# A change to a kernel

A Trainium2 kernel in raw Bass. Each change is traced through the code before it is run; then its result is given, and at the end why.

## The inputs

The reference program's inputs, by name, type and shape:

~~~text
x: float32 [2, 128, 256]
ctx_1024: float32 [2, 2048, 128]
mask_BxS2_bf1: bool [2, 2048]
L0_xattn_Wq: float32 [256, 2048]
L0_xattn_Wk: float32 [128, 1024]
L0_xattn_Wv: float32 [128, 1024]
L0_xattn_Wo: float32 [2048, 256]
L0_attn_w_qkv: float32 [256, 768]
L0_attn_w_out: float32 [256, 256]
L0_attn_q_gain: float32 [16]
L0_ffn_router_weight: float32 [8, 256]
L0_ffn_router_bias: float32 [8]
L0_ffn_gate_up_proj: float32 [8, 256, 512]
L0_ffn_gate_up_proj_bias: float32 [8, 512]
L0_ffn_down_proj: float32 [8, 256, 256]
L0_ffn_down_proj_bias: float32 [8, 256]
~~~

## The kernel

This version passes the check below. Parts that the changes do not touch are left out, as marked.

~~~python
import concourse.bass as bass
from concourse import mybir
from contextlib import ExitStack
import math
def perceiver_block(nc, x, ctx, mask, Wq, Wk, Wv, Wo, w_qkv, w_out, q_gain, router_w, router_b,
                    gate_up, gate_up_bias, down, down_bias, rope, out):
    f32, f32r, bf16, u8 = mybir.dt.float32, mybir.dt.float32r, mybir.dt.bfloat16, mybir.dt.uint8
    ALU, ACT, AX = mybir.AluOpType, mybir.ActivationFunctionType, mybir.AxisListType
    P = 128
    B, T, D = x.shape
    KEYS, DV = ctx.shape[1], ctx.shape[2]
    DC = D // P
    H = Wq.shape[1] // P
    G = Wk.shape[1] // P
    KB = KEYS // P
    PAIRS = B * G
    SH = 16
    SD = D // SH
    E, TWO_I = gate_up.shape[0], gate_up.shape[2]
    IC = TWO_I // 2 // P
    SCALE = 1.0 / math.sqrt(P)
    MASKED = 3.0e38
    CAUSAL = -3.0e38
    LN_EPS, UNIT_EPS = 1e-5, 1e-6
    ALPHA, LIMIT = 1.702, 7.0
    es = ExitStack()
    with es:
        at = {"next": (nc.sbuf_base + 63) // 64 * 64}
        def size(dt):
            return {f32: 4, f32r: 4, bf16: 2, u8: 1}[dt]
        def sb(name, shape, dt, over=None):
            n = size(dt)
            for s in shape[1:]:
                n *= s
            n = (n + 31) // 32 * 32
            if over is None:
                offset = at["next"]
                at["next"] += n
            else:
                offset = over["next"]
                over["next"] += n
                assert over["next"] <= over["end"], name
            return nc.alloc_sbuf_tensor_at(name, shape, dt, offset=offset)
        def region(nbytes):
            start = at["next"]
            at["next"] += nbytes
            return lambda skip=0: {"next": start + skip, "end": start + nbytes}
        def sem(name):
            return es.enter_context(nc.semaphore(name))
# ... lines 50 to 54 left out
        att_acc = sb("att_acc", [P, B, 2, D], f32)
        w_qkv_s = sb("w_qkv_s", [P, DC, 3 * D], f32)
        w_out_s = sb("w_out_s", [P, DC, D], f32)
        gain_b = sb("gain_b", [P, SH], f32)
        rope_s = sb("rope_s", [P, 2, SD], f32)
        router_wT = sb("router_wT", [P, DC, E], f32)
        router_bb = sb("router_bb", [P, E], f32)
        gu_biasT = sb("gu_biasT", [P, IC, 2, E], f32)
        down_b = sb("down_b", [E, D], f32)
        causal = sb("causal", [P, P], f32)
        lower = sb("lower", [P, E, E], f32)
        minus_half = sb("minus_half", [P, 2 * SH], f32)
        ln_st = sb("ln_st", [P, 3, B, 6], f32)
        ln_mv = sb("ln_mv", [P, 3, B, 2], f32)
        ln_ve = sb("ln_ve", [P, 3, B], f32)
        ln_rs = sb("ln_rs", [P, 3, B], f32)
        row_max = sb("row_max", [P, 2, 8], f32)
        neg_max = sb("neg_max", [P, 2, 2], f32)
        row_sum = sb("row_sum", [P, 2, 4], f32)
        head_sum = sb("head_sum", [P, 2, 2], f32)
        head_inv = sb("head_inv", [P, 2, 2], f32)
        q_pair = sb("q_pair", [P, 2 * P], f32)
        u_s = sb("u_s", [P, 2 * P], f32)
# ... lines 78 to 118 left out
        EA, DA = 3, 2
# ... lines 120 to 132 left out
        part = KB * P * 4
        def per_row(name, shape, dt, piece, skip):
            out_ = []
            for b in range(B):
                o = r_ctx((2 * piece + b) * part + skip)
                out_.append(sb(f"{name}{b}", [P] + shape, dt, o))
                assert o["next"] <= r_ctx()["next"] + (2 * piece + b + 1) * part, name
            return out_
# ... lines 141 to 143 left out
        h1 = per_row("h1", [D], f32, 0, 7168)
        sq = per_row("sq", [2 * D], f32, 1, 0)
        res = per_row("res", [D], f32, 1, 0)
        hT1 = per_row("hT1", [DC * P], f32, 1, 2048)
# ... lines 148 to 151 left out
        yT = per_row("yT", [DC * P], f32, 1, 7168)
        sm1 = per_row("sm1", [SH, P], f32, 2, 0)
        p1T = per_row("p1T", [2, 4, P], f32, 3, 0)
        x1 = per_row("x1", [D], f32, 3, 4096)
        x2 = per_row("x2", [D], f32, 3, 5120)
        hT2 = per_row("hT2", [DC, T], f32, 3, 6144)
# ... lines 158 to 160 left out
        norm_s = per_row("norm_s", [4, 2 * SH], f32, 0, 7168)
# ... lines 162 to 164 left out
        gap = per_row("gap", [4], f32, 1, 1088)
        rank = per_row("rank", [E], f32, 1, 1120)
# ... lines 167 to 169 left out
        ps = es.enter_context(nc.psum_tensor("ps", [P, 8 * 512], f32))
        def bank(k, n=512):
            return ps[:, 512 * k:512 * k + n]
# ... lines 173 to 185 left out
        u_ready, u_copied, proj_ready, proj_added = sem("u_ready"), sem("u_copied"), sem("proj_ready"), sem("proj_added")
        sums_ready, inv_ready = sem("sums_ready"), sem("inv_ready")
# ... lines 188 to 192 left out
        def engines_of(task):
            kind, n = task
            if kind == "ctx":
                return ("act", "dve")
            if kind == "wp":
                return ("act",) if n % 2 else ("dve",)
            return ("act",) if kind in on_act else ("dve",)
        def evacuated(task):
            e = engines_of(task)[-1]
            upto = prep[:prep.index(task) + 1]
            return (prep_act if e == "act" else prep_dve), sum(e in engines_of(t) for t in upto)
        n_act = sum("act" in engines_of(t) for t in prep)
        n_dve = sum("dve" in engines_of(t) for t in prep)
        def pair_loop(eng, body):
            body(0, 0)
            body(1, 1)
            with eng.Fori(1, G // 2) as two:
                body(two * 2, 2)
                body(two * 2 + 1, 3)
            for m in range(G, PAIRS + 2):
                body(m, m)
        def wait_above(eng, s, value, at_value):
            if at_value > 0:
                eng.wait_ge(s, value)
        def live(p):
            return 0 <= p < PAIRS
        def norm_count(n, b):
            return b if n == 0 else B + 2 * b + n - 1
        def norm_stats(dve, n, b, src):
            k = norm_count(n, b)
            dve.bn_stats(ln_st[:, n, b, :], src).then_inc(ln_stat, 1)
            dve.wait_ge(ln_stat, k + 1)
            dve.bn_aggr(ln_mv[:, n, b, :], ln_st[:, n, b, :]).then_inc(ln_aggr, 1)
            dve.wait_ge(ln_aggr, k + 1)
            dve.tensor_scalar(ln_ve[:, n, b:b + 1], ln_mv[:, n, b, 1:2], LN_EPS, None, ALU.add).then_inc(ln_var, 1)
        def norm_root(pool, n, b):
            k = norm_count(n, b)
            pool.wait_ge(ln_var, k + 1)
            pool.tensor_tensor(ln_rs[:, n, b:b + 1], ln_ve[:, n, b:b + 1], minus_half[:, 0:1], ALU.pow).then_inc(ln_rstd, 1)
        def norm_apply(dve, n, b, src, dst):
            k = norm_count(n, b)
            dve.wait_ge(ln_rstd, k + 1)
            dve.tensor_scalar(dst, src, ln_mv[:, n, b, 0:1], ln_rs[:, n, b:b + 1], ALU.subtract, ALU.mult).then_inc(ln_out, 1)
        s_ = {name: sem(name) for name in (
            "qkz_clear", "norm_sums", "norm_inv", "up_min", "up_ready", "qk_pe", "squares", "self_nb",
            "self_exp", "self_pT", "self_y", "pT_act", "gap", "gap_exp", "gate_min", "tanh_ready",
            "res_added", "att_sum", "x1_ready", "norm_a", "norm_gain", "normed", "rotated", "qk_final",
            "self_scores", "self_max", "pT_dve", "self_inv", "y_ready", "self_proj", "x2_ready",
            "router_ready", "lg", "top", "cmp", "before", "above", "ranked", "gap_one", "second", "gap_inv",
            "both", "gates_ready", "gatesT", "gatesT_copied", "bias_ready", "res_init", "gu_pe", "glu",
            "down_ready", "act_ready", "hT1_pe", "hT1_ready", "v_pe", "v_ready", "qkTa_ready", "qkTb_ready",
            "yT_pe", "yT_ready", "hT2_pe", "hT2_ready", "qkTa_pe", "qkTb_pe",)}.__getitem__
        A_BANK, B_BANK = 2, 3
        def run_steps(eng, step, steps):
            for name, n in steps:
                step(eng, name, n)
        SELF = ["x1", "h1", "hT1", "qk", "v", "gain", "unit", "rope", "qkTa", "qkTb", "S0", "S1", "S2", "S3",
                "T0", "T1", "Y0", "T2", "Y1", "T3", "Y2", "Y3", "y", "yT", "proj", "h2", "hT2", "router", "rank", "weigh",
                "gT", "bias"]
        SELF_0 = [(name, 0) for name in SELF]
        BESIDE = {}
        for n, step in enumerate(SELF_0):
            BESIDE[G + 2 + n // 8, n % 8] = [step]
        TAIL = [(name, 1) if isinstance(name, str) else ("expert", name) for name in (
            "x1", "h1", 0, "hT1", "qk", 1, "v", "gain", "unit", "rope", 2, "qkTa", "qkTb", "S0", 3, "S1", "S2", "S3", 4,
            "T0", "T1", "Y0", "T2", 5, "Y1", "T3", "Y2", "Y3", 6, "y", "yT", 7, "proj", "h2", "hT2", "router", 8, "rank",
            "weigh", "gT", 9, "bias", 10, 11, 12, 13, 14, 15, 16, 17)]
        def pool_step(pool, name, b):
            if name == "x1":
                pool.wait_ge(proj_added, G * (b + 1))
                pool.memset(qkz[b][:, :, :], 0.0).then_inc(s_("qkz_clear"), 1)
                norm_root(pool, 1, b)
            elif name == "qk":
                pool.wait_ge(s_("norm_sums"), b + 1)
                pool.tensor_tensor(norm_s[b][:, 2, :], norm_s[b][:, 1, :], minus_half[:, :], ALU.pow).then_inc(s_("norm_inv"), 1)
            elif name == "proj":
                norm_root(pool, 2, b)
            elif name == "expert" and b < B * E:
                pool.wait_ge(s_("up_min"), b + 1)
                pool.tensor_scalar(up_1[:, b % 2, :], up_c[:, b % 2, :], -LIMIT, 1.0, ALU.max, ALU.add).then_inc(s_("up_ready"), 1)
        def act_step(act, name, b):
            def copy_out(wait_for, dst, src, done):
                act.wait_ge(s_(wait_for), b + 1)
                act.activation(dst, src, ACT.Copy).then_inc(s_(done), 1)
            if name == "hT1":
                copy_out("hT1_pe", hT1[b][:, :], bank(A_BANK, DC * P), "hT1_ready")
            elif name == "qk":
                act.wait_ge(s_("qk_pe"), b + 1)
                act.activation(sq[b][:, :], bank(B_BANK), ACT.Square).then_inc(s_("squares"), 1)
            elif name == "v":
                copy_out("v_pe", v1[b][:, :], bank(A_BANK, D), "v_ready")
# ... lines 284 to 287 left out
            elif name[0] == "S":
                g = int(name[1])
                act.wait_ge(s_("self_nb"), 4 * b + g + 1)
                for n in range(4 * g, 4 * g + 4):
                    last = act.activation(sm1[b][:, n, :], sm1[b][:, n, :], ACT.Exp, bias=stat_s[:, b, 1, n:n + 1],
                                          accum_out=stat_s[:, b, 2, n:n + 1])
                last.then_inc(s_("self_exp"), 1)
            elif name in ("T0", "T2"):
                g = int(name[1])
                act.wait_ge(s_("self_pT"), 4 * b + g + 1)
                if g == 2:
                    act.wait_ge(s_("self_y"), 4 * b + 1)
                act.activation(p1T[b][:, 0, :, :], bank(A_BANK), ACT.Copy).then_inc(s_("pT_act"), 1)
            elif name == "yT":
                copy_out("yT_pe", yT[b][:, :], bank(A_BANK, DC * P), "yT_ready")
            elif name == "hT2":
                copy_out("hT2_pe", hT2[b][:, :, :], bank(A_BANK, DC * P), "hT2_ready")
            elif name == "rank":
                act.wait_ge(s_("gap"), b + 1)
                act.activation(gap[b][:, 1:2], gap[b][:, 0:1], ACT.Exp).then_inc(s_("gap_exp"), 1)
            elif name == "expert" and b < B * E:
                act.wait_ge(s_("gate_min"), b + 1)
                act.activation(tanh_s[:, b % 2, :], gate_s[:, b % 2, :], ACT.Tanh, scale=ALPHA / 2).then_inc(s_("tanh_ready"), 1)
            elif name == "expert" and b == B * E:
                store(act, 0)
        def store(act, b=B - 1):
            act.wait_ge(s_("res_added"), E * (b + 1))
            act.dma_start(out[b], res[b][:, :]).then_inc(out_stored, 16)
            if b == B - 1:
                act.wait_ge(out_stored, 16 * B)
        def dve_step(dve, name, b):
            if name == "x1":
                dve.wait_ge(proj_added, G * (b + 1))
                dve.tensor_tensor(y1[b][:, :], att_acc[:, b, 0, :], att_acc[:, b, 1, :], ALU.add).then_inc(s_("att_sum"), 1)
                dve.wait_ge(s_("att_sum"), b + 1)
                dve.scalar_tensor_tensor(out=x1[b][:, :], in0=y1[b][:, :], scalar=attend[:, b:b + 1], in1=xt[:, b, :],
                                         op0=ALU.mult, op1=ALU.add).then_inc(s_("x1_ready"), 1)
                dve.wait_ge(s_("x1_ready"), b + 1)
                norm_stats(dve, 1, b, x1[b][:, :])
            elif name == "h1":
                norm_apply(dve, 1, b, x1[b][:, :], h1[b][:, :])
            elif name == "qk":
                dve.wait_ge(s_("squares"), b + 1)
                dve.tensor_reduce(norm_s[b][:, 0, :], sq[b][:, :].rearrange("p (h d) -> p h d", d=SD), AX.X, ALU.add).then_inc(s_("norm_a"), 1)
                dve.wait_ge(s_("norm_a"), b + 1)
                dve.tensor_scalar(norm_s[b][:, 1, :], norm_s[b][:, 0, :], UNIT_EPS, None, ALU.add).then_inc(s_("norm_sums"), 1)
            elif name == "unit":
                dve.wait_ge(s_("norm_inv"), b + 1)
                dve.wait_ge(small_in, 16 * 6)
                dve.tensor_tensor(norm_s[b][:, 3, 0:SH], norm_s[b][:, 2, 0:SH], gain_b[:, :], ALU.mult)
                dve.tensor_copy(norm_s[b][:, 3, SH:2 * SH], norm_s[b][:, 2, SH:2 * SH]).then_inc(s_("norm_gain"), 1)
                dve.wait_ge(s_("norm_gain"), b + 1)
                dve.wait_ge(s_("qkz_clear"), b + 1)
                qk_v = bank(B_BANK).rearrange("p (w n two d) -> p w n two d", w=2, two=2, d=SD)
                rg_v = norm_s[b][:, 3, :].rearrange("p (w n two) -> p w n two", w=2, two=2)
                for w in range(2):
                    dve.tensor_tensor(even[b][:, w], qk_v[:, w, :, 0, :], rg_v[:, w, :, 0:1].broadcast_to([P, SH // 2, SD]), ALU.mult)
                    dst = qkz[b][:, 1 + w, :].rearrange("p (n two d) -> p n two d", two=2, d=SD)
                    last = dve.tensor_tensor(dst[:, :, 1, :], qk_v[:, w, :, 1, :], rg_v[:, w, :, 1:2].broadcast_to([P, SH // 2, SD]), ALU.mult)
                last.then_inc(s_("normed"), 1)
            elif name == "rope":
                dve.wait_ge(s_("normed"), b + 1)
                ev = even[b][:, :, :, :].rearrange("p w n d -> p (w n) d")
                ra = rot_a[b][:, :, :, :].rearrange("p w n d -> p (w n) d")
                rb = rot_b[b][:, :, :, :].rearrange("p w n d -> p (w n) d")
                HD = SD // 2
                dve.tensor_tensor(ra, ev, rope_s[:, 0:1, :].broadcast_to([P, SH, SD]), ALU.mult)
                dve.tensor_tensor(rb[:, :, 0:HD], ev[:, :, HD:SD], rope_s[:, 1:2, 0:HD].broadcast_to([P, SH, HD]), ALU.mult)
                dve.tensor_tensor(rb[:, :, HD:SD], ev[:, :, 0:HD], rope_s[:, 1:2, HD:SD].broadcast_to([P, SH, HD]), ALU.mult)\
                    .then_inc(s_("rotated"), 1)
                dve.wait_ge(s_("rotated"), b + 1)
                for w in range(2):
                    dst = qkz[b][:, 2 * w, :].rearrange("p (n two d) -> p n two d", two=2, d=SD)
                    last = dve.tensor_tensor(dst[:, :, 0, :], rot_a[b][:, w], rot_b[b][:, w], ALU.add)
                last.then_inc(s_("qk_final"), 1)
            elif name[0] == "S":
                g = int(name[1])
                dve.wait_ge(consts_ready, 2)
                dve.wait_ge(s_("self_scores"), 4 * b + g + 1)
                for r in range(4):
                    n = 4 * g + r
                    last = dve.tensor_tensor_reduce(sm1[b][:, n, :], bank(A_BANK + g % 2)[:, r * P:(r + 1) * P], causal[:, :],
                                                    1.0, CAUSAL, ALU.add, ALU.max, stat_s[:, b, 0, n:n + 1])
                last.then_inc(s_("self_max"), 1)
                dve.wait_ge(s_("self_max"), 4 * b + g + 1)
                dve.tensor_scalar(stat_s[:, b, 1, 4 * g:4 * g + 4], stat_s[:, b, 0, 4 * g:4 * g + 4], -1.0, None, ALU.mult)\
# ... lines 374 to 380 left out
            elif name == "y":
# ... lines 382 to 388 left out
                for c in range(2):
                    for r in range(2):
                        last = dve.tensor_tensor(o_v[:, c, :, r, :], y_v[:, c, :, r, :],
                                                 l_v[:, c, :, r:r + 1].broadcast_to([P, 4, SD]), ALU.mult)
                last.then_inc(s_("y_ready"), 1)
            elif name == "proj":
                dve.wait_ge(s_("self_proj"), b + 1)
                dve.tensor_tensor(x2[b][:, :], x1[b][:, :], bank(B_BANK, D), ALU.add).then_inc(s_("x2_ready"), 1)
                dve.wait_ge(s_("x2_ready"), b + 1)
                norm_stats(dve, 2, b, x2[b][:, :])
            elif name == "h2":
                norm_apply(dve, 2, b, x2[b][:, :], h1[b][:, :])
            elif name == "router":
                dve.wait_ge(s_("router_ready"), b + 1)
                dve.tensor_tensor(lg[b][:, :], bank(B_BANK, E), router_bb[:, :], ALU.add).then_inc(s_("lg"), 1)
                dve.wait_ge(s_("lg"), b + 1)
                dve.max(top[b][:, :], lg[b][:, :]).then_inc(s_("top"), 1)
# ... lines 406 to 409 left out
                dve.wait_ge(s_("top"), b + 1)
                dve.tensor_tensor(gap[b][:, 0:1], top[b][:, 1:2], top[b][:, 0:1], ALU.subtract).then_inc(s_("gap"), 1)
            elif name == "rank":
                dve.wait_ge(s_("cmp"), b + 1)
                dve.tensor_tensor(cmp_b[b][:, :, :], cmp_b[b][:, :, :], lower[:, :, :], ALU.mult).then_inc(s_("before"), 1)
                dve.wait_ge(s_("before"), b + 1)
                dve.tensor_tensor(cmp_a[b][:, :, :], cmp_a[b][:, :, :], cmp_b[b][:, :, :], ALU.add).then_inc(s_("above"), 1)
                dve.wait_ge(s_("above"), b + 1)
                dve.tensor_reduce(rank[b][:, :], cmp_a[b][:, :, :], AX.X, ALU.add).then_inc(s_("ranked"), 1)
            elif name == "weigh":
                dve.wait_ge(s_("gap_exp"), b + 1)
                dve.tensor_scalar(gap[b][:, 2:3], gap[b][:, 1:2], 1.0, None, ALU.add).then_inc(s_("gap_one"), 1)
                dve.wait_ge(s_("ranked"), b + 1)
                dve.tensor_scalar(pick[b][:, 0, :], rank[b][:, :], 1.0, gap[b][:, 1:2], ALU.is_equal, ALU.mult).then_inc(s_("second"), 1)
                dve.wait_ge(s_("gap_one"), b + 1)
                dve.reciprocal(gap[b][:, 3:4], gap[b][:, 2:3]).then_inc(s_("gap_inv"), 1)
                dve.wait_ge(s_("second"), b + 1)
                dve.scalar_tensor_tensor(out=pick[b][:, 1, :], in0=rank[b][:, :], scalar=0.0, in1=pick[b][:, 0, :],
                                         op0=ALU.is_equal, op1=ALU.add).then_inc(s_("both"), 1)
                dve.wait_ge(s_("gap_inv"), b + 1)
                dve.wait_ge(s_("both"), b + 1)
                dve.tensor_scalar(gates[b][:, 0, :], pick[b][:, 1, :], gap[b][:, 3:4], None, ALU.mult)
                dve.tensor_scalar(gates[b][:, 1, :], pick[b][:, 1, :], gap[b][:, 3:4], 0.5, ALU.mult, ALU.mult).then_inc(s_("gates_ready"), 1)
            elif name == "gT":
                dve.wait_ge(s_("gatesT"), b + 1)
# ... lines 435 to 470 left out
        def pe_step(pe, name, b):
# ... lines 472 to 558 left out
            elif name == "expert":
# ... lines 560 to 578 left out
                if n >= 2:
# ... lines 580 to 584 left out
                    if o >= 2:
                        pe.wait_ge(s_("res_added"), o - 1)
                    w = down_a[:, e] if e < DA else down_b_[:, e - DA]
                    for ic in range(IC):
# ... lines 589 to 593 left out
        def _(sp):
# ... lines 595 to 597 left out
            for b in range(B):
                if b == 0:
                    sp.dma_start(ctx_s[:, 0:KB, :], ctx_v[:, 0]).then_inc(ctx_in[0], 16)
                    for i in range(4):
                        w = H * P // 4
                        sp.dma_start(wq_s[:, :, i * w:(i + 1) * w],
                                     Wq.rearrange("(c p) n -> p c n", p=P)[:, :, i * w:(i + 1) * w]).then_inc(wq_in[i], 16)
                else:
                    sp.dma_start(ctx_s[:, KB:2 * KB, :], ctx_v[:, 1]).then_inc(ctx_in[1], 16)
            sp.dma_start(wv_s[:, :], Wv).then_inc(wv_in, 16)
            sp.dma_start(wo_s[:, :, :], Wo.rearrange("(h p) n -> p h n", p=P)).then_inc(wo_in, 16)
# ... lines 609 to 626 left out
        def _(pool):
            pool.memset(ident[:, :], 0.0).then_inc(pool_set, 1)
            pool.memset(minus_half[:, :], -0.5).then_inc(pool_set, 1)
            pool.memset(causal[:, :], 0.0).then_inc(pool_set, 1)
            pool.memset(lower[:, :, :], 1.0).then_inc(pool_set, 1)
# ... lines 632 to 640 left out
            def split_ctx(j):
                part = slice(4 * j, 4 * j + 4)
                pool.wait_ge(ctx_rounded, j + 1)
                pool.tensor_tensor(ctx_lo[:, part, :], ctx_s[:, part, :], ctx_hi[:, part, :].bitcast(f32), ALU.subtract)\
                    .then_inc(ctx_split, 1)
            def split_q(m, par, m_at):
                if m_at >= 2:
                    pool.wait_ge(scores_ready, 8 * (m - 1))
                wait_above(pool, q_split_ready, m, m_at)
                src = qp[:, bass.ds(m * (2 * P), 2 * P)]
                pool.tensor_copy(q_pair[:, :], src)
                pool.tensor_copy(qs_hi[:, par, :], src).then_inc(q_hi_ready, 1)
                pool.wait_ge(q_hi_ready, m + 1)
                pool.tensor_tensor(qs_lo[:, par, :], q_pair[:, :], qs_hi[:, par, :].bitcast(f32), ALU.subtract)\
                    .then_inc(q_split_ready, 1)
# ... lines 656 to 658 left out
            pool.wait_ge(s, v)
            split_q(0, 0, 0)
            split_q(1, 1, 1)
            with pool.Fori(1, G // 2) as two:
                split_q(two * 2, 0, 2)
                split_q(two * 2 + 1, 1, 3)
            for m in range(G, PAIRS):
                split_q(m, m % 2, m)
                if m == G + 3:
                    run_steps(pool, pool_step, [("x1", 0), ("qk", 0)])
                if m == G + 5:
                    run_steps(pool, pool_step, [("proj", 0)])
            run_steps(pool, pool_step, TAIL)
        @block.tensor
        def _(pe):
            pe.wait_ge(ident_ready, 1)
            for k, task in enumerate(prep):
                kind, n = task
                if k >= 8:
                    s, v = evacuated(prep[k - 8])
                    pe.wait_ge(s, v)
                bk = bank(k % 8)
                if kind in ("wkT", "wvT"):
                    pe.wait_ge(wk_in if kind == "wkT" else wv_in, 16)
                    src = wk_s if kind == "wkT" else wv_s
                    for i in range(4):
# ... lines 685 to 733 left out
            def body(m, a):
                par = a % 2
                for i in range(8):
                    if live(a):
                        b, h = a // G, i // 4
                        if i == 0:
                            pe.wait_ge(q_split_ready, m + 1)
                        wait_above(pe, scores_drained, 8 * m + i - 1, 8 * a + i - 1)
                        dst = bank(i % 2)
                        keys = slice((i % 4) * 512, (i % 4 + 1) * 512)
                        qh, ql = qs_hi[:, par, h * P:(h + 1) * P], qs_lo[:, par, h * P:(h + 1) * P]
                        pe.matmul(dst, qh, ctxT_hi[:, b, keys], start=True, stop=False)
                        pe.matmul(dst, qh, ctxT_lo[:, b, keys], start=False, stop=False)
                        mm = pe.matmul(dst, ql, ctxT_hi[:, b, keys], start=False, stop=True)
                        mm.then_inc(scores_ready, 1)
                    d = 1 if i >= 2 else 2
                    t = (i - 2) % 8
                    if live(a - d) or live(a - (1 if i >= 4 else 2)):
                        wait_above(pe, lo_ready, 8 * m + i - 11, 8 * a + i - 11)
                    if live(a - d):
                        if t % 4 == 0:
                            pe.wait_ge(exps, 4 * (m - d) + 3 + t // 4)
                        for j in range(4):
                            kb, h = 2 * t + j // 2, j % 2
                            mm = pe.transpose(bank(4 + t % 2)[:, j * P:(j + 1) * P],
                                              probs[:, (a - d) % 2, h, kb * P:(kb + 1) * P], ident[:, :])
                        mm.then_inc(pT_ready, 1)
                    d = 1 if i >= 4 else 2
                    t = (i - 4) % 8
                    if live(a - d):
                        b = (a - d) // G
                        if t == 0:
                            wait_above(pe, u_copied, m - d, a - d)
                        for j in range(2):
                            kb = 2 * t + j
                            hi, lo = pT_hi[:, t % 4, j * 2 * P:(j + 1) * 2 * P], pT_lo[:, t % 4, j * 2 * P:(j + 1) * 2 * P]
                            ch, cl = ctx_hi[:, b * KB + kb, :], ctx_lo[:, b * KB + kb, :]
                            pe.matmul(bank(6, 2 * P), ch, hi, start=(kb == 0), stop=False)
                            pe.matmul(bank(6, 2 * P), ch, lo, start=False, stop=False)
                            mm = pe.matmul(bank(6, 2 * P), cl, hi, start=False, stop=(kb == KB - 1))
                        if t == 7:
                            mm.then_inc(u_ready, 1)
                    if i == 6 and live(a - 2):
                        b = (a - 2) // G
                        pe.wait_ge(u_copied, m - 1)
                        wait_above(pe, proj_added, m - 2, a - 2)
                        for h in range(2):
                            w = wprime_v[:, bass.ds((m - 2 - G * b) * (2 * D) + h * D, D)]
                            mm = pe.matmul(bank(7)[:, h * D:(h + 1) * D], u_s[:, h * P:(h + 1) * P], w, start=True, stop=True)
                        mm.then_inc(proj_ready, 1)
                    run_steps(pe, pe_step, BESIDE.get((m, i), ()) if isinstance(m, int) else ())
            wprime_v = wprime[:, :, :].rearrange("p h n -> p (h n)")
            pair_loop(pe, body)
            run_steps(pe, pe_step, TAIL)
        @block.scalar
        def _(act):
            act.dma_start(mask_u8[:, :, :].rearrange("p b n -> p (b n)"), mask.rearrange("b n -> (b n)").partition_broadcast(P)).then_inc(mask_in, 16)
            act.dma_start(gu_bias[:, :], gate_up_bias).then_inc(small_in, 16)
            act.dma_start(router_s[:, :], router_w).then_inc(small_in, 16)
            act.dma_start(router_bb[:, :], router_b.partition_broadcast(P)).then_inc(small_in, 16)
            act.dma_start(gain_b[:, :], q_gain.partition_broadcast(P)).then_inc(small_in, 16)
            act.dma_start(rope_s[:, :, :], rope).then_inc(small_in, 16)
            act.dma_start(down_b[:, :], down_bias).then_inc(small_in, 16)
            for k, task in enumerate(prep):
# ... lines 798 to 800 left out
                if kind == "ctx":
                    if n % 4 == 0:
                        act.wait_ge(ctx_in[n // 4], 16)
                    act.activation(ctx_hi[:, 4 * n:4 * n + 4, :], ctx_s[:, 4 * n:4 * n + 4, :], ACT.Copy).then_inc(ctx_rounded, 1)
                act.wait_ge(prep_pe, k + 1)
                bk = bank(k % 8)
# ... lines 807 to 811 left out
                    o_ = qT[:, n % 2, :]
                elif kind == "wvT":
                    o_ = wvT[:, 4 * n:4 * n + 4, :].rearrange("p g c -> p (g c)")
                elif kind == "wp":
                    o_ = wprime[:, 2 * n:2 * n + 2, :].rearrange("p g c -> p (g c)")
                act.activation(o_, bk, ACT.Copy).then_inc(prep_act, 1)
            act.wait_ge(ctx_split, 8)
            def body(m, a):
                for i in range(8):
                    if i == 4 and live(a - 2):
                        act.wait_ge(u_ready, m - 1)
                        act.activation(u_s[:, :], bank(6, 2 * P), ACT.Copy).then_inc(u_copied, 1)
                    d = 1 if i >= 2 else 2
                    t = (i - 2) % 8
                    if live(a - d):
                        act.wait_ge(pT_ready, 8 * m + i - 9)
                        act.activation(pT_hi[:, t % 4, :], bank(4 + t % 2), ACT.Copy).then_inc(hi_ready, 1)
                    if i % 2 == 1:
                        d, h, half = (0, 0, (i - 5) // 2) if i >= 5 else (1, 1, (i - 1) // 2)
                        if live(a - d):
                            par, c = (a - d) % 2, 2 * h + half
                            act.wait_ge(nb_ready, 2 * (m - d) + h + 1)
                            act.activation(probs[:, par, h, half * 1024:(half + 1) * 1024],
                                           scores[:, h, half * 1024:(half + 1) * 1024], ACT.Exp,
                                           bias=neg_max[:, par, h:h + 1], scale=SCALE,
                                           accum_out=row_sum[:, par, c:c + 1]).then_inc(exps, 1)
                    run_steps(act, act_step, BESIDE.get((m, i), ()) if isinstance(m, int) else ())
            pair_loop(act, body)
            run_steps(act, act_step, TAIL)
            store(act)
        @block.vector
        def _(dve):
            dve.memset(att_acc[:, :, :, :], 0.0).then_inc(acc_clear, 1)
            dve.wait_ge(x_in, 16)
            for b in range(B):
                norm_stats(dve, 0, b, xt[:, b, :])
            for b in range(B):
                norm_apply(dve, 0, b, xt[:, b, :], h0[:, b, :])
            for k, task in enumerate(prep):
# ... lines 851 to 854 left out
                if kind == "ctx":
# ... lines 856 to 860 left out
                    if n == 3:
                        dve.wait_ge(mask_in, 16)
                        dve.tensor_scalar(mask_bias[:, :, :], mask_u8[:, :, :], 1.0, MASKED, ALU.subtract, ALU.mult).then_inc(mask_ready, 1)
                        dve.tensor_reduce(attend[:, :], mask_u8[:, :, :], AX.X, ALU.max).then_inc(mask_ready, 1)
                    continue
# ... lines 866 to 874 left out
                elif kind == "qp":
                    for b in range(B):
                        last = dve.tensor_copy(qp[:, (b * G + n) * 2 * P:(b * G + n + 1) * 2 * P].rearrange("p (h t) -> p h t", h=2),
                                               bk.rearrange("p (h b t) -> p h b t", h=2, b=B)[:, :, b, :])
                    last.then_inc(prep_dve, 1)
                    continue
                elif kind == "wp":
                    o_ = wprime[:, 2 * n:2 * n + 2, :].rearrange("p g c -> p (g c)")
                dve.tensor_copy(o_, bk).then_inc(prep_dve, 1)
            dve.wait_ge(ctx_split, 8)
            dve.wait_ge(mask_ready, 2)
            dve.wait_ge(acc_clear, 2)
            def body(m, a):
                for i in range(8):
                    d = 1 if i >= 2 else 2
                    t = (i - 2) % 8
                    if live(a):
                        dve.wait_ge(scores_ready, 8 * m + i + 1)
                        wait_above(dve, exps, 4 * m + i // 2 - 3, 4 * a + i // 2 - 3)
                        wait_above(dve, scores_drained, 8 * m + i, 8 * a + i)
                    if live(a - d):
                        dve.wait_ge(hi_ready, 8 * m + i - 9)
                        dve.tensor_tensor(pT_lo[:, t % 4, :], bank(4 + t % 2), pT_hi[:, t % 4, :].bitcast(f32),
                                          ALU.subtract).then_inc(lo_ready, 1)
                    if live(a):
                        b, h, par = a // G, i // 4, a % 2
                        keys = slice((i % 4) * 512, (i % 4 + 1) * 512)
                        dve.tensor_tensor_reduce(scores[:, h, keys], bank(i % 2), mask_bias[:, b, keys], 1.0,
                                                 row_max[:, par, i - 1:i] if i % 4 else -MASKED,
                                                 ALU.add, ALU.max, row_max[:, par, i:i + 1]).then_inc(scores_drained, 1)
                        if i % 4 == 3:
                            dve.wait_ge(scores_drained, 8 * m + i + 1)
                            dve.tensor_scalar(neg_max[:, par, h:h + 1], row_max[:, par, i:i + 1], -SCALE, None,
                                              ALU.mult).then_inc(nb_ready, 1)
                    if i == 6 and live(a - 1):
                        par = (a - 1) % 2
                        dve.wait_ge(exps, 4 * m)
                        dve.tensor_reduce(head_sum[:, par, :], row_sum[:, par, :].rearrange("p (h two) -> p h two", two=2),
                                          AX.X, ALU.add).then_inc(sums_ready, 1)
                        dve.wait_ge(sums_ready, m)
                        dve.reciprocal(head_inv[:, par, :], head_sum[:, par, :]).then_inc(inv_ready, 1)
                    if i == 7 and live(a - 2):
                        b, par = (a - 2) // G, a % 2
                        dve.wait_ge(proj_ready, m - 1)
                        wait_above(dve, proj_added, m - 2, a - 2)
                        dve.wait_ge(inv_ready, m - 1)
                        for h in range(2):
                            last = dve.scalar_tensor_tensor(out=att_acc[:, b, h, :], in0=bank(7)[:, h * D:(h + 1) * D],
                                                            scalar=head_inv[:, par, h:h + 1], in1=att_acc[:, b, h, :],
                                                            op0=ALU.mult, op1=ALU.add)
                        last.then_inc(proj_added, 1)
                    run_steps(dve, dve_step, BESIDE.get((m, i), ()) if isinstance(m, int) else ())
            pair_loop(dve, body)
            run_steps(dve, dve_step, TAIL)
_INS = ['x', 'ctx_1024', 'mask_BxS2_bf1', 'L0_xattn_Wq', 'L0_xattn_Wk', 'L0_xattn_Wv', 'L0_xattn_Wo', 'L0_attn_w_qkv',
        'L0_attn_w_out', 'L0_attn_q_gain', 'L0_ffn_router_weight', 'L0_ffn_router_bias', 'L0_ffn_gate_up_proj',
        'L0_ffn_gate_up_proj_bias', 'L0_ffn_down_proj', 'L0_ffn_down_proj_bias']
_OUTS = [((2, 128, 256), 'float32')]
def _rope_table(tokens=128, width=16, base=10000.0):
    import numpy as _np
    half = width // 2
    freq = _np.float32(base) ** (-_np.arange(half, dtype=_np.float32) / _np.float32(half))
    theta = _np.arange(tokens, dtype=_np.float32)[:, None] * freq[None, :]
    c, s = _np.cos(theta), _np.sin(theta)
    return _np.stack([_np.concatenate([c, c], 1), _np.concatenate([-s, s], 1)], 1).astype(_np.float32)
def kernel(**inputs):
# ... lines 941 to 946 left out
    for name in _INS + ['rope']:
# ... lines 948 to 951 left out
        args.append(nc.dram_tensor(f"in_{name}_dram", a.shape, _mybir.dt.from_np(a.dtype), kind="ExternalInput").ap())
    for i, (shape, dtype) in enumerate(_OUTS):
        dt = _mybir.dt.from_np(_np.dtype(dtype))
        args.append(nc.dram_tensor(f"out_{i}_dram", shape, dt, kind="ExternalOutput").ap())
# ... lines 956 to 960 left out
~~~

## The check

Each version is built for the chip and then run in the instruction-level simulator with its race detector on. The run must end, and the outputs must be finite and agree with the reference within bounds. A version can fail by a data race, a semaphore race, a deadlock, NaN or inf, wrong values, a read of memory that it has not written, or a refusal by the build. The simulator fills memory that was never written with NaN and refuses most reads of bytes that still belong to an earlier tile.

## Change 1, to the kernel above

~~~diff
--- before.py
+++ after.py
@@ -4,7 +4,7 @@
 import math
 def perceiver_block(nc, x, ctx, mask, Wq, Wk, Wv, Wo, w_qkv, w_out, q_gain, router_w, router_b,
                     gate_up, gate_up_bias, down, down_bias, rope, out):
-    f32, f32r, bf16, u8 = mybir.dt.float32, mybir.dt.float32r, mybir.dt.bfloat16, mybir.dt.uint8
+    f32, i32, f32r, bf16, u8 = mybir.dt.float32, mybir.dt.int32, mybir.dt.float32r, mybir.dt.bfloat16, mybir.dt.uint8
     ALU, ACT, AX = mybir.AluOpType, mybir.ActivationFunctionType, mybir.AxisListType
     P = 128
     B, T, D = x.shape
@@ -22,6 +22,7 @@
     MASKED = 3.0e38
     CAUSAL = -3.0e38
     LN_EPS, UNIT_EPS = 1e-5, 1e-6
+    ROOT_BITS = float(0x5F3759DF)
     ALPHA, LIMIT = 1.702, 7.0
     es = ExitStack()
     with es:
@@ -63,7 +64,7 @@
         down_b = sb("down_b", [E, D], f32)
         causal = sb("causal", [P, P], f32)
         lower = sb("lower", [P, E, E], f32)
-        minus_half = sb("minus_half", [P, 2 * SH], f32)
+        minus_half = sb("minus_half", [P, 1], f32)
         ln_st = sb("ln_st", [P, 3, B, 6], f32)
         ln_mv = sb("ln_mv", [P, 3, B, 2], f32)
         ln_ve = sb("ln_ve", [P, 3, B], f32)
@@ -234,9 +235,9 @@
             dve.wait_ge(ln_rstd, k + 1)
             dve.tensor_scalar(dst, src, ln_mv[:, n, b, 0:1], ln_rs[:, n, b:b + 1], ALU.subtract, ALU.mult).then_inc(ln_out, 1)
         s_ = {name: sem(name) for name in (
-            "qkz_clear", "norm_sums", "norm_inv", "up_min", "up_ready", "qk_pe", "squares", "self_nb",
-            "self_exp", "self_pT", "self_y", "pT_act", "gap", "gap_exp", "gate_min", "tanh_ready",
-            "res_added", "att_sum", "x1_ready", "norm_a", "norm_gain", "normed", "rotated", "qk_final",
+            "qkz_clear", "up_min", "up_ready", "qk_pe", "squares", "self_nb", "self_exp", "self_pT",
+            "self_y", "pT_act", "gap", "gap_exp", "gate_min", "tanh_ready", "res_added", "root_y", "root_u",
+            "att_sum", "x1_ready", "norm_a", "norm_sums", "norm_gain", "normed", "rotated", "qk_final",
             "self_scores", "self_max", "pT_dve", "self_inv", "y_ready", "self_proj", "x2_ready",
             "router_ready", "lg", "top", "cmp", "before", "above", "ranked", "gap_one", "second", "gap_inv",
             "both", "gates_ready", "gatesT", "gatesT_copied", "bias_ready", "res_init", "gu_pe", "glu",
@@ -246,15 +247,22 @@
         def run_steps(eng, step, steps):
             for name, n in steps:
                 step(eng, name, n)
-        SELF = ["x1", "h1", "hT1", "qk", "v", "gain", "unit", "rope", "qkTa", "qkTb", "S0", "S1", "S2", "S3",
-                "T0", "T1", "Y0", "T2", "Y1", "T3", "Y2", "Y3", "y", "yT", "proj", "h2", "hT2", "router", "rank", "weigh",
-                "gT", "bias"]
-        SELF_0 = [(name, 0) for name in SELF]
-        BESIDE = {}
-        for n, step in enumerate(SELF_0):
-            BESIDE[G + 2 + n // 8, n % 8] = [step]
+        SELF_0 = [
+            ("x1", "dve", 0), ("h1", "dve", 1), ("hT1", "pe", 2), ("hT1", "act", 3), ("qk", "pe", 4), ("qk", "act", 5),
+            ("v", "pe", 5), ("v", "act", 6), ("qk", "dve", 7), ("inv1", "dve", 8), ("inv2", "dve", 9), ("unit", "dve", 10),
+            ("rope", "dve", 11), ("qkTa", "pe", 12), ("qkTa", "act", 13), ("qkTb", "pe", 13), ("qkTb", "act", 14),
+            ("S0", "pe", 15), ("S0", "dve", 16), ("S0", "act", 17), ("S1", "pe", 17), ("S1", "dve", 18), ("S1", "act", 19),
+            ("S2", "pe", 19), ("S2", "dve", 20), ("S2", "act", 21), ("S3", "pe", 21), ("S3", "dve", 22), ("S3", "act", 23),
+            ("T0", "pe", 23), ("T0", "act", 24), ("T1", "pe", 25), ("Y0", "pe", 26), ("T1", "dve", 26), ("T2", "pe", 27),
+            ("Y1", "pe", 28), ("T2", "act", 28), ("T3", "pe", 29), ("Y2", "pe", 30), ("T3", "dve", 30), ("Y3", "pe", 31),
+            ("y", "dve", 32), ("yT", "pe", 33), ("yT", "act", 34), ("proj", "pe", 35), ("proj", "dve", 36), ("h2", "dve", 38),
+            ("hT2", "pe", 39), ("hT2", "act", 40), ("router", "pe", 41), ("router", "dve", 42), ("rank", "act", 43),
+            ("rank", "dve", 43), ("weigh", "dve", 44), ("gT", "pe", 45), ("gT", "dve", 46), ("bias", "pe", 47), ("bias", "dve", 48)]
+        def beside(eng, m, i):
+            return [(name, 0) for name, e, slot in SELF_0 if e == eng and m == G + 2 + slot // 8 and i == slot % 8] \
+                if isinstance(m, int) else []
         TAIL = [(name, 1) if isinstance(name, str) else ("expert", name) for name in (
-            "x1", "h1", 0, "hT1", "qk", 1, "v", "gain", "unit", "rope", 2, "qkTa", "qkTb", "S0", 3, "S1", "S2", "S3", 4,
+            "x1", "h1", 0, "hT1", "qk", 1, "v", "inv1", "inv2", "unit", "rope", 2, "qkTa", "qkTb", "S0", 3, "S1", "S2", "S3", 4,
             "T0", "T1", "Y0", "T2", 5, "Y1", "T3", "Y2", "Y3", 6, "y", "yT", 7, "proj", "h2", "hT2", "router", 8, "rank",
             "weigh", "gT", 9, "bias", 10, 11, 12, 13, 14, 15, 16, 17)]
         def pool_step(pool, name, b):
@@ -262,9 +270,6 @@
                 pool.wait_ge(proj_added, G * (b + 1))
                 pool.memset(qkz[b][:, :, :], 0.0).then_inc(s_("qkz_clear"), 1)
                 norm_root(pool, 1, b)
-            elif name == "qk":
-                pool.wait_ge(s_("norm_sums"), b + 1)
-                pool.tensor_tensor(norm_s[b][:, 2, :], norm_s[b][:, 1, :], minus_half[:, :], ALU.pow).then_inc(s_("norm_inv"), 1)
             elif name == "proj":
                 norm_root(pool, 2, b)
             elif name == "expert" and b < B * E:
@@ -315,6 +320,14 @@
             act.dma_start(out[b], res[b][:, :]).then_inc(out_stored, 16)
             if b == B - 1:
                 act.wait_ge(out_stored, 16 * B)
+        def newton(dve, b, k):
+            y, s, u = norm_s[b][:, 2, :], norm_s[b][:, 1, :], norm_s[b][:, 0, :]
+            dve.wait_ge(s_("root_y"), 4 * b + k + 1)
+            dve.scalar_tensor_tensor(out=u, in0=y, scalar=-0.5, in1=y, op0=ALU.mult, op1=ALU.mult).then_inc(s_("root_u"), 1)
+            dve.wait_ge(s_("root_u"), 6 * b + 2 * k + 1)
+            dve.tensor_tensor(u, u, s, ALU.mult).then_inc(s_("root_u"), 1)
+            dve.wait_ge(s_("root_u"), 6 * b + 2 * k + 2)
+            dve.scalar_tensor_tensor(out=y, in0=u, scalar=1.5, in1=y, op0=ALU.add, op1=ALU.mult).then_inc(s_("root_y"), 1)
         def dve_step(dve, name, b):
             if name == "x1":
                 dve.wait_ge(proj_added, G * (b + 1))
@@ -331,8 +344,14 @@
                 dve.tensor_reduce(norm_s[b][:, 0, :], sq[b][:, :].rearrange("p (h d) -> p h d", d=SD), AX.X, ALU.add).then_inc(s_("norm_a"), 1)
                 dve.wait_ge(s_("norm_a"), b + 1)
                 dve.tensor_scalar(norm_s[b][:, 1, :], norm_s[b][:, 0, :], UNIT_EPS, None, ALU.add).then_inc(s_("norm_sums"), 1)
+                dve.wait_ge(s_("norm_sums"), b + 1)
+                dve.tensor_scalar(norm_s[b][:, 2, :].bitcast(i32), norm_s[b][:, 1, :].bitcast(i32), -0.5, ROOT_BITS,
+                                  ALU.mult, ALU.add).then_inc(s_("root_y"), 1)
+                newton(dve, b, 0)
+            elif name in ("inv1", "inv2"):
+                newton(dve, b, int(name[3]))
             elif name == "unit":
-                dve.wait_ge(s_("norm_inv"), b + 1)
+                dve.wait_ge(s_("root_y"), 4 * (b + 1))
                 dve.wait_ge(small_in, 16 * 6)
                 dve.tensor_tensor(norm_s[b][:, 3, 0:SH], norm_s[b][:, 2, 0:SH], gain_b[:, :], ALU.mult)
                 dve.tensor_copy(norm_s[b][:, 3, SH:2 * SH], norm_s[b][:, 2, SH:2 * SH]).then_inc(s_("norm_gain"), 1)
@@ -665,7 +684,7 @@
             for m in range(G, PAIRS):
                 split_q(m, m % 2, m)
                 if m == G + 3:
-                    run_steps(pool, pool_step, [("x1", 0), ("qk", 0)])
+                    run_steps(pool, pool_step, [("x1", 0)])
                 if m == G + 5:
                     run_steps(pool, pool_step, [("proj", 0)])
             run_steps(pool, pool_step, TAIL)
@@ -761,27 +780,26 @@
                     d = 1 if i >= 4 else 2
                     t = (i - 4) % 8
                     if live(a - d):
-                        b = (a - d) // G
+                        b, u_bank = (a - d) // G, bank(6 + (a - d) % 2, 2 * P)
                         if t == 0:
-                            wait_above(pe, u_copied, m - d, a - d)
+                            wait_above(pe, proj_added, m - d - 1, a - d - 1)
                         for j in range(2):
                             kb = 2 * t + j
                             hi, lo = pT_hi[:, t % 4, j * 2 * P:(j + 1) * 2 * P], pT_lo[:, t % 4, j * 2 * P:(j + 1) * 2 * P]
                             ch, cl = ctx_hi[:, b * KB + kb, :], ctx_lo[:, b * KB + kb, :]
-                            pe.matmul(bank(6, 2 * P), ch, hi, start=(kb == 0), stop=False)
-                            pe.matmul(bank(6, 2 * P), ch, lo, start=False, stop=False)
-                            mm = pe.matmul(bank(6, 2 * P), cl, hi, start=False, stop=(kb == KB - 1))
+                            pe.matmul(u_bank, ch, hi, start=(kb == 0), stop=False)
+                            pe.matmul(u_bank, ch, lo, start=False, stop=False)
+                            mm = pe.matmul(u_bank, cl, hi, start=False, stop=(kb == KB - 1))
                         if t == 7:
                             mm.then_inc(u_ready, 1)
                     if i == 6 and live(a - 2):
                         b = (a - 2) // G
                         pe.wait_ge(u_copied, m - 1)
-                        wait_above(pe, proj_added, m - 2, a - 2)
                         for h in range(2):
                             w = wprime_v[:, bass.ds((m - 2 - G * b) * (2 * D) + h * D, D)]
-                            mm = pe.matmul(bank(7)[:, h * D:(h + 1) * D], u_s[:, h * P:(h + 1) * P], w, start=True, stop=True)
+                            mm = pe.matmul(bank(6 + a % 2)[:, h * D:(h + 1) * D], u_s[:, h * P:(h + 1) * P], w, start=True, stop=True)
                         mm.then_inc(proj_ready, 1)
-                    run_steps(pe, pe_step, BESIDE.get((m, i), ()) if isinstance(m, int) else ())
+                    run_steps(pe, pe_step, beside('pe', m, i))
             wprime_v = wprime[:, :, :].rearrange("p h n -> p (h n)")
             pair_loop(pe, body)
             run_steps(pe, pe_step, TAIL)
@@ -818,14 +836,14 @@
             act.wait_ge(ctx_split, 8)
             def body(m, a):
                 for i in range(8):
-                    if i == 4 and live(a - 2):
-                        act.wait_ge(u_ready, m - 1)
-                        act.activation(u_s[:, :], bank(6, 2 * P), ACT.Copy).then_inc(u_copied, 1)
                     d = 1 if i >= 2 else 2
                     t = (i - 2) % 8
                     if live(a - d):
                         act.wait_ge(pT_ready, 8 * m + i - 9)
                         act.activation(pT_hi[:, t % 4, :], bank(4 + t % 2), ACT.Copy).then_inc(hi_ready, 1)
+                    if i == 4 and live(a - 2):
+                        act.wait_ge(u_ready, m - 1)
+                        act.activation(u_s[:, :], bank(6 + a % 2, 2 * P), ACT.Copy).then_inc(u_copied, 1)
                     if i % 2 == 1:
                         d, h, half = (0, 0, (i - 5) // 2) if i >= 5 else (1, 1, (i - 1) // 2)
                         if live(a - d):
@@ -835,7 +853,7 @@
                                            scores[:, h, half * 1024:(half + 1) * 1024], ACT.Exp,
                                            bias=neg_max[:, par, h:h + 1], scale=SCALE,
                                            accum_out=row_sum[:, par, c:c + 1]).then_inc(exps, 1)
-                    run_steps(act, act_step, BESIDE.get((m, i), ()) if isinstance(m, int) else ())
+                    run_steps(act, act_step, beside('act', m, i))
             pair_loop(act, body)
             run_steps(act, act_step, TAIL)
             store(act)
@@ -884,10 +902,23 @@
             dve.wait_ge(ctx_split, 8)
             dve.wait_ge(mask_ready, 2)
             dve.wait_ge(acc_clear, 2)
+            def add_head(m, a, h):
+                b, par = (a - 2) // G, a % 2
+                if h == 0:
+                    dve.wait_ge(proj_ready, m - 1)
+                    wait_above(dve, proj_added, m - 2, a - 2)
+                    dve.wait_ge(inv_ready, m - 1)
+                last = dve.scalar_tensor_tensor(out=att_acc[:, b, h, :], in0=bank(6 + a % 2)[:, h * D:(h + 1) * D],
+                                                scalar=head_inv[:, par, h:h + 1], in1=att_acc[:, b, h, :],
+                                                op0=ALU.mult, op1=ALU.add)
+                if h == 1:
+                    last.then_inc(proj_added, 1)
             def body(m, a):
                 for i in range(8):
                     d = 1 if i >= 2 else 2
                     t = (i - 2) % 8
+                    if i == 7 and live(a - 2):
+                        add_head(m, a, 0)
                     if live(a):
                         dve.wait_ge(scores_ready, 8 * m + i + 1)
                         wait_above(dve, exps, 4 * m + i // 2 - 3, 4 * a + i // 2 - 3)
@@ -913,17 +944,7 @@
                                           AX.X, ALU.add).then_inc(sums_ready, 1)
                         dve.wait_ge(sums_ready, m)
                         dve.reciprocal(head_inv[:, par, :], head_sum[:, par, :]).then_inc(inv_ready, 1)
-                    if i == 7 and live(a - 2):
-                        b, par = (a - 2) // G, a % 2
-                        dve.wait_ge(proj_ready, m - 1)
-                        wait_above(dve, proj_added, m - 2, a - 2)
-                        dve.wait_ge(inv_ready, m - 1)
-                        for h in range(2):
-                            last = dve.scalar_tensor_tensor(out=att_acc[:, b, h, :], in0=bank(7)[:, h * D:(h + 1) * D],
-                                                            scalar=head_inv[:, par, h:h + 1], in1=att_acc[:, b, h, :],
-                                                            op0=ALU.mult, op1=ALU.add)
-                        last.then_inc(proj_added, 1)
-                    run_steps(dve, dve_step, BESIDE.get((m, i), ()) if isinstance(m, int) else ())
+                    run_steps(dve, dve_step, beside('dve', m, i))
             pair_loop(dve, body)
             run_steps(dve, dve_step, TAIL)
 _INS = ['x', 'ctx_1024', 'mask_BxS2_bf1', 'L0_xattn_Wq', 'L0_xattn_Wk', 'L0_xattn_Wv', 'L0_xattn_Wo', 'L0_attn_w_qkv',
~~~

### Trace

1. The diff in order:
   - `i32` and `ROOT_BITS` are added.
   - `minus_half` shrinks to `[P, 1]`.
   - Semaphore `norm_inv` goes; `root_y` and `root_u` come.
   - `SELF`/`BESIDE` become a per-engine slot table `SELF_0` with `beside(eng, m, i)`. In `TAIL`, "gain" becomes "inv1", "inv2".
   - Pool's "qk" step goes, along with its call at `m == G + 3`.
   - `newton` is added on Vector, on `norm_s` rows 0, 1 and 2.
   - PE: u and its projection alternate over banks 6 and 7; the waits on `proj_added` move.
   - ACT: the `u_s` copy moves after the `pT_hi` copy of i=4 and reads bank 6 + a%2.
   - Vector: `add_head` puts head 0 before the i=7 drain and head 1 somewhere later, in a place to be checked.

2. Does the smaller `minus_half` starve a reader? The remaining printed reader is `norm_root`, with `minus_half[:, 0:1]`. The wide reader was Pool's "qk", now removed. Pool writes the column with `pool.memset(minus_half[:, :], -0.5)`. Closed.

3. Root seed: `norm_s` row 1 is written under `norm_sums`, waited for at b+1. The seed computes bits·(-0.5) + 0x5F3759DF as int32. The Trainium skill says that integer operands are converted to fp32, exact only below 2^24, so the seed is rounded to a step of at most 128, a tiny relative error. Three Newton steps, y·(1.5 − 0.5·s·y²), repair that. Sums are positive because of `UNIT_EPS`.

4. `root_y` counts for b=0: seed 1, k=0 waits 1 and gives 2, k=1 waits 2 and gives 3, k=2 waits 3 and gives 4. "unit" waits 4. For b=1 the seed gives 5, k=0 waits 4+0+1 = 5, and the end is 8, as "unit" waits. `root_u` for b=0, k=0: waits 1 and 2 are met by the two increments; k=1 waits 3 and 4. For b=1, k=0 it waits 7 after six from b=0. Row 0 is overwritten only after `norm_sums` shows its reader finished. Closed.

5. Banks 6/7: pair p accumulates in bank 6 + p%2. At i=4, t=0, d=1, so a = p+1 and the wait is `proj_added` ≥ p−1 once p−1 > 0. For p=2 that is 1: pair 0 has been added and bank 6 is free. For p=3 it is 2: bank 7 is free. For p=0 and 1 no predecessor pair exists.
   The projection of a−2 overwrites its own u bank after `pe.wait_ge(u_copied, m - 1)`, which covers the ACT read. The concurrent accumulation of a−1 is in the other bank, so `start=True` does not clear its written bits.

6. Could PE leave the pair loop with bank 6 still being read by Vector? At m = PAIRS+1, i=3 PE waits `lo_ready` 8m−8, met by Vector's i=1 subtraction, which follows the adds of m = PAIRS on a strict FIFO engine. That orders the add of pair PAIRS−2. The later tail steps are partly left out and not guessed at.

7. Head 1 of `add_head`: the diff shows `add_head(m, a, 0)` before the i=7 drain, and the old block is removed. The only visible lines that could call `add_head(m, a, 1)` lie between these hunks. The hunk ranges must be checked: the hunk at old line 884 runs to new line 924 and the next begins at old 913, new 944. The offset is +31 in both, so nothing was added between. No call with h=1 is printed anywhere in the diff. 

8. Correction to step 1: head 1 is not placed later; it is never called. In `body` the sole call is `add_head(m, a, 0)`. The increment sits under `if h == 1: last.then_inc(proj_added, 1)`, and the old increment went with the removed block. So `proj_added` stays 0 for the whole run.

9. Who waits on it?
   - m=2: Vector runs `add_head(2, 2, 0)` at i=7. It waits `proj_ready` ≥ 1 and `inv_ready` ≥ 1. `wait_above(dve, proj_added, 0, 0)` emits nothing. The add of head 0 runs, with no increment.
   - m=3, i=4: PE starts u of pair 2 with `wait_above(pe, proj_added, 1, 1)`, that is ≥ 1. The value is 0 and PE stops.
   - m=3, i=7: Vector's `add_head` would wait `proj_added` ≥ 1 before anything else in that i. It also waits `proj_ready` ≥ 2, from PE's i=6, behind the stopped wait.
   
   Neither wait can be met by any printed instruction. Both "x1" steps also wait for `proj_added` ≥ G·(b+1). The stop is independent of the schedule.

10. Does the slot table hold apart from that? Vector's "proj" for row 0 is slot 36, hence m = G+2+4 = G+6, i=4. Formerly its index was 24, hence m = G+5, i=0. Pool still runs `("proj", 0)` after `split_q` of m = G+5, where `norm_root(pool, 2, 0)` waits `ln_var` ≥ 4. That fourth increment comes from Vector at m = G+6, i=4.
    Vector reaches that only after `scores_ready` ≥ 8(G+6)+1. PE needs `q_split_ready` ≥ G+7 for those scores, and Pool gives that in `split_q(G+6)`, queued behind its own wait. With G = 8, PAIRS = 16, pair 14 is live, and this is a cycle.

11. Is G large enough? The passing code needs m = G+5 below PAIRS = 2G, or Pool's row-0 "proj" would never run, so G > 5. With an even G of 6 the cycle of step 10 would vanish, but slot 48 would fall at m = 14, past the last m = 13, so row 0's "bias" step would be dropped. The `wvT` slices of four groups point to 8. The second hang therefore stands too, but later.

12. Remaining places: ACT's moved `u_s` copy waits `u_ready` ≥ m−1, given by PE at i=3 of that m. The `pT_hi` copy of i=4 before it needs PE's i=4 transposes; PE's i=4 wait on `lo_ready` 8m−7 is met by Vector's i=2 work. That causes no cycle. Slots for T and Y run in producer-before-consumer order (T0 act 24, T1 pe 25, Y0 pe 26, T2 act 28); their PE bodies are left out.

13. Ranking: first, the missing head-1 call leaves `proj_added` at 0, so PE stops for ever at pair 2 and Vector with it, on every schedule. Second, the Pool/Vector/PE cycle around `("proj", 0)` at m = G+6. The values lost from head 1 never reach a comparison. The forecast is a deadlock.

Verdict before the run: it deadlocks (chance of passing: 2 in 100).

### Result

The version deadlocked.

~~~text
DeadlockException: Deadlock detected!
simulate(): machine quiescent with 18 timeline(s) still parked — deadlock:
  The program has branches, so an instruction said to be still to come may never run.
  Core 0: PE is stuck at I-959 (Matmult, kernel.py:790): proj_added (Sem157) is 0 and must be >= 1. Nothing found on this core adds to it.
  Core 0: PL is stuck at I-273 (EventSemaphore, just before kernel.py:670): scores_ready (Sem147) is 29 and must be >= 32. PE I-689 (Matmult, kernel.py:766) adds 1 on each pass of its loop, and PE is stuck in that loop at I-959; 79 more instructions would add to it.
  Core 0: ACT is stuck at I-2803 (Activation, kernel.py:843): pT_ready (Sem151
~~~

## Trying a fix

Steps 7 to 9 found it: no `add_head(m, a, 1)` call, hence PE's line, `proj_added` at 0 against 1, at m=3, i=4. Pool's 29 against 32 follows; ACT's line is cut. Step 10's cycle is mended too, by moving Pool's `("proj", 0)` to G + 6.

~~~diff
--- before.py
+++ after.py
@@ -686,5 +686,5 @@
                 if m == G + 3:
                     run_steps(pool, pool_step, [("x1", 0)])
-                if m == G + 5:
+                if m == G + 6:
                     run_steps(pool, pool_step, [("proj", 0)])
             run_steps(pool, pool_step, TAIL)
@@ -945,4 +945,6 @@
                         dve.wait_ge(sums_ready, m)
                         dve.reciprocal(head_inv[:, par, :], head_sum[:, par, :]).then_inc(inv_ready, 1)
+                    if i == 7 and live(a - 2):
+                        add_head(m, a, 1)
                     run_steps(dve, dve_step, beside('dve', m, i))
             pair_loop(dve, body)
~~~

Head 1 restores one `proj_added` increment per pair, at the old place after the i=7 drain. Pool now gives `split_q` of G + 6 before it waits for Vector's fourth `ln_var`. In the loop a=2 emits no `proj_added` wait on PE, but `scores_drained` from later Vector work orders the bank reuse. The int32 root seed, hidden so far, and left-out step bodies under the new slots remain the risks; a pass is likelier than not. Chance of passing: 82 in 100.

The patched version passed the check.

The run confirms that no wait is left unmet and that the outputs with the int32 root seed are within bounds; the patched version was not run on a chip. The patch cures the fault and keeps the rest of the change: head 0 stays before the i=7 drain, head 1 returns to the old place. Neither hunk was tested alone, so the need for the Pool move rests on step 10's counts.

## Why change 1 failed

By the code, a wait for a value above 0 whose semaphore nobody increments never passes; the old loop over both heads carried that increment on its last add. For the second fault, an engine may not wait for a result whose producer needs that engine's own later step; formerly Vector's "proj" stood at m = G + 5, i = 0, behind scores already fed. A chip would hang too, by the page "Debugging Trainium Hangs" of the Trainium skill, which names unsatisfiable semaphore waits.

The trace in hindsight. The trace's forecast of a deadlock was right. Steps 7 to 9 decided it: the missing h = 1 call, the increment under it, and PE's stop at m = 3, i = 4.

Step 1 is false in "head 1 somewhere later", as step 8 corrects. Step 9 is false in "before anything else in that i": `add_head` waits for `proj_ready` ≥ 2 first, then for `proj_added`.

Step 5 is false in "For p=3 it is 2". Pair 3 begins in the loop at m = 4, and pair 5 at m = 6, with a = 2, where `a - d - 1` is 0 and `wait_above` emits nothing. The bank is still safe: PE's i = 4 wait for `scores_drained` ≥ 8m + 3 comes from Vector's drain of i = 2, behind the previous body's adds on the same engine.

Step 11 inferred G = 8; the message fits that, since 15 further instructions in the loop plus 8 · 8 after it make 79. The second fault of step 10 was masked in the failing run: Vector's fourth `ln_var` comes only at m = 14. The patched version removes it with `if m == G + 6:`. Step 12 left the PE bodies of T and Y open.

To carry over. When a loop block is split into a helper that signals only for its last part, check that every part is still called and count the semaphore's increments against each remaining wait. When steps move to later slots, check that another engine's wait for their results does not stand before a step of that engine which they now need; if it does, move the wait behind that step.
